# A change to a kernel

A Trainium2 kernel in raw Bass. Each change is traced through the code before it is run; then its result is given, and at the end why.

## The inputs

From the reference program:

~~~python
kernel_name = 'mk_metaformer_d1_conv_nhwc128_9d13c5'
~~~

The reference program's inputs, by name, type and shape:

~~~text
x: float32 [4, 256, 128, 128]
L0_conv_wq: float32 [256, 256]
L0_conv_wk: float32 [256, 256]
L0_conv_wv: float32 [256, 256]
L0_conv_wo: float32 [256, 256]
L0_conv_rq: float32 [16, 16, 128, 128]
L0_conv_rk: float32 [16, 16, 128, 128]
L0_conv_rv: float32 [16, 16, 128, 128]
L0_conv_Gq: float32 [16, 1, 1, 1]
L0_conv_Gk: float32 [16, 1, 1, 1]
L0_conv_Gv1: float32 [16, 1, 1, 1]
L0_conv_Gv2: float32 [16, 1, 1, 1]
L0_ffn_gate_w: float32 [64, 128]
L0_ffn_gate_b: float32 [64]
L0_ffn_weight1: float32 [64, 129, 512]
L0_ffn_weight2: float32 [64, 513, 128]
~~~

## The kernel

This version passes the check below. Parts that the changes do not touch are left out, as marked.

~~~python
from contextlib import ExitStack
import concourse.bass as bass
from concourse import mybir
P = 128
ALU = mybir.AluOpType
ACT = mybir.ActivationFunctionType
BF16 = mybir.dt.bfloat16
F32 = mybir.dt.float32
U32 = mybir.dt.uint32
AX_X = mybir.AxisListType.X
N, C, H, W = 4, 256, 128, 128
NH = 16
HD = C // NH
PIX = H * W
CHALF = C // P
EXPERTS, TOPK, HID = 64, 8, 512
CONV_EPS, TOKEN_EPS = 1e-6, 1e-5
ROOT = float(C) ** -0.25
BANK = 512
class Scope:
    def __init__(self, nc, ctx, phase):
        self.nc, self.ctx, self.phase = nc, ctx, phase
    def sb(self, name, shape, dt=F32):
        return self.ctx.enter_context(self.nc.sbuf_tensor(f"{self.phase}_{name}", shape, dt))
    def ps(self, name, shape, dt=F32):
        return self.ctx.enter_context(self.nc.psum_tensor(f"{self.phase}_{name}", shape, dt))
    def sem(self, name):
        return self.ctx.enter_context(self.nc.semaphore(f"{self.phase}_{name}"))
# ... lines 29 to 49 left out
        rv_loaded = [s.sem(f"rv_loaded{u}") for u in range(2)]
# ... lines 51 to 77 left out
        def _(act):
            with act.Fori(0, NH // 2) as i:
                for u in range(2):
                    act.wait_ge(rv_copied, 4 * (2 * i + u) + 8)
                    act.dma_start(d["rv_t"][bass.ds(2 * i + u, 1)].rearrange("h w x -> (h w) x"),
                                  rv_out[u][:, :, :].rearrange("w j c -> w (j c)")).then_inc(rv_stored[u], 16)
            for u in range(2):
                act.wait_ge(rv_stored[u], 16 * (NH // 2 + 1))
# ... lines 86 to 112 left out
        def _(pool):
            make_identity(pool, ident, ident_zero, ident_ready)
# ... lines 115 to 134 left out
ROWS = 8
CHUNK = ROWS * W
NCHUNK = N * PIX // CHUNK
GROUPS = CHALF * ROWS
class LayerNorm:
    TICKS = 8
# ... lines 141 to 187 left out
def project(nc, d):
    with ExitStack() as ctx:
        s = Scope(nc, ctx, "proj")
        TILES = 8
# ... lines 192 to 204 left out
        v_done, v_read = s.sem("v_done"), s.sem("v_read")
        stored = [s.sem(f"stored{u}") for u in range(2)]
        v_stored = [s.sem(f"v_stored{u}") for u in range(2)]
# ... lines 208 to 228 left out
                def normalise(m, v):
                    dve.wait_ge(x_loaded[v], 16 * m + 32 - 16 * v)
                    ln.mean_of(dve, x[v][:, :, :], m)
                    ln.centre(dve, x[v][:, :, :], m).then_inc(centred, 1)
                    ln.variance(dve, m)
                    dve.wait_ge(v_done, 4 * m + 4)
                    ln.scale(dve, xn[v][:, :, :].rearrange("c a (i w) -> c (a i) w", w=W), m).then_inc(xn_ready, 1)
# ... lines 236 to 254 left out
                def store(m, v):
                    act.wait_ge(qk_read, TILES * m + TILES + 4)
                    act.dma_start(d["qk"][:, bass.ds(m * CHUNK, CHUNK)].rearrange("(t o) x -> o t x", t=4), qk_out[v][:, :, :]).then_inc(stored[v], 16)
                    act.wait_ge(v_read, 4 * m + 8)
                    act.dma_start(d["v_t"][:, :, bass.ds(m * ROWS, ROWS), :].rearrange("h w i c -> w h (i c)"),
                                  v_out[v][:, :, :, :].rearrange("w h i c -> w h (i c)")).then_inc(v_stored[v], 16)
# ... lines 261 to 307 left out
IU = 64
HU = H // IU
UPH = N * HU
UNITS = NH * UPH
G = 4
JG = W // G
JB = BANK // IU
ROUNDS = JG // JB
PR = 8
PIECES = IU // PR
FILLS = IU // 16
QROWS = 32
QUARTERS = IU // QROWS
JT = 4 * JB
TILES_R = JG // JT
STORES_R = W // JT
def attend(nc, d):
    with ExitStack() as ctx:
        s = Scope(nc, ctx, "att")
        rs = s.sb("rs", [P, JG, W])
        gain = s.sb("gain", [P, 1])
        qk = s.sb("qk", [P, IU, JG])
        own_q = [s.sb(f"own_q{b}", [P, QROWS // G, W]) for b in range(2)]
        own_k = [s.sb(f"own_k{b}", [P, QROWS // G, W]) for b in range(2)]
        rv = s.sb("rv", [P, W, HD])
        vt = s.sb("vt", [P, IU, HD])
        scores = [s.sb(f"scores{v}", [P, IU, W]) for v in range(2)]
        att_v = [s.sb(f"att_v{b}", [P, 4, W]) for b in range(2)]
        att_r = s.sb("att_r", [P, IU, JT])
        negmax, total, inverse = ([s.sb(f"{n}{v}", [P, IU]) for v in range(2)] for n in ("negmax", "total", "inverse"))
        ps = s.ps("ps", [P, 8, BANK])
        rs_loaded, gain_loaded, rs_ready, qk_loaded, rv_loaded, v_loaded = (s.sem(n) for n in ("rs_loaded", "gain_loaded", "rs_ready", "qk_loaded", "rv_loaded", "v_loaded"))
        own_loaded = [s.sem(f"own_loaded{b}") for b in range(2)]
        rel_done, own_done, rel_read, added = (s.sem(n) for n in ("rel_done", "own_done", "rel_read", "added"))
        maxed, exped, summed, inverted, normed = (s.sem(n) for n in ("maxed", "exped", "summed", "inverted", "normed"))
        v_done, r_done, v_read, r_read = (s.sem(n) for n in ("v_done", "r_done", "v_read", "r_read"))
        v_stored = [s.sem(f"v_stored{b}") for b in range(2)]
        r_stored = s.sem("r_stored")
        block = ctx.enter_context(nc.Block())
        def steps(eng, step):
            step(0, 0, True, False, False)
            step(1, 1, True, True, False)
            with eng.Fori(1, UNITS // 2) as i:
                for v in range(2):
                    step(2 * i + v, v, True, True)
            step(UNITS, 0, False, True)
        def later(eng, semaphore, value):
            if not (isinstance(value, int) and value <= 0):
                eng.wait_ge(semaphore, value)
        @block.sync
        def _(sp):
            tables = (d["rq"], d["rk"])
            att_v_out = d["att_v"].rearrange("n c (i w) -> n c i w", w=W)
            def load_relative(h, u):
                later(sp, rel_done, ROUNDS * u)
                for g in range(G):
                    for t in range(2):
                        at = slice(32 * g + HD * t, 32 * g + HD * t + HD)
                        sp.dma_start(rs[at, :, :].rearrange("c j w -> c (j w)"),
                                     tables[t][:, bass.ds(h, 1), g * JG:(g + 1) * JG, :].rearrange("c h j w -> (c h) (j w)")).then_inc(rs_loaded, 16)
                        sp.dma_start(gain[at, :], d["gain_t"][t, bass.ds(h, 1)].to_broadcast([HD, 1])).then_inc(gain_loaded, 16)
            def load_qk(h, k, u):
                later(sp, rel_done, ROUNDS * u)
                pixel = (k // HU) * PIX + (k % HU) * IU * W
                for g in range(G):
                    sp.dma_start(qk[32 * g:32 * g + 32, :, :],
                                 d["qk"][bass.ds(h * 32, 32), pixel:pixel + IU * W].rearrange("r (i w) -> r i w", w=W)[:, :, g * JG:(g + 1) * JG]).then_inc(qk_loaded, 16)
            def load_own(h, k, u, q):
                later(sp, own_done, PIECES * u + (q - 1) * (PIECES // QUARTERS))
                pixel = (k // HU) * PIX + (k % HU) * IU * W + q * QROWS * W
                for t, tile in ((0, own_q), (1, own_k)):
                    for g in range(G):
                        rows = d["qk"][bass.ds(h * 32 + t * HD, HD), pixel:pixel + QROWS * W].rearrange("r (a x) -> r a x", a=QROWS // 16)
                        sp.dma_start(tile[q % 2][32 * g:32 * g + HD, :, :].rearrange("r (a i) w -> r a (i w)", i=4),
                                     rows[:, :, 4 * g * W:(4 * g + 4) * W]).then_inc(own_loaded[q % 2], 16)
            def load_v(h, k, u):
                later(sp, v_done, FILLS * u)
                row = (k // HU) * H + (k % HU) * IU
                sp.dma_start(vt[:, :, :].rearrange("w i c -> w (i c)"),
                             d["v_t"][bass.ds(h, 1), :, row:row + IU, :].rearrange("h w i c -> (h w) (i c)")).then_inc(v_loaded, 16)
            def load_rv(h, u):
                later(sp, r_done, FILLS * u)
                sp.dma_start(rv[:, :, :].rearrange("w j c -> w (j c)"), d["rv_t"][bass.ds(h, 1)].rearrange("h w x -> (h w) x")).then_inc(rv_loaded, 16)
            def store_v(h, k, u, b):
                sp.wait_ge(v_read, FILLS * u + b + 1)
                n, row = k // HU, (k % HU) * IU + 16 * b
                for g in range(G):
                    sp.dma_start(att_v_out[n, bass.ds(h * HD, HD), row:row + 16, :].rearrange("c (r g) w -> c r g w", g=G)[:, :, g, :],
                                 att_v[b % 2][32 * g:32 * g + HD, :, :]).then_inc(v_stored[b % 2], 16)
            def store_r(h, k, u, b):
                sp.wait_ge(r_read, FILLS * u + 4 * b + 4)
                n, row = k // HU, (k % HU) * IU
                for g in range(G):
                    sp.dma_start(d["att_r"][n, bass.ds(h * HD, HD), g * TILES_R + b, row:row + IU, :], att_r[32 * g:32 * g + HD, :, :]).then_inc(r_stored, 16)
            def unit(h, k, u, first, last):
                nh, nk = (h, k + 1) if k + 1 < UPH else (h + 1, 0)
                ph, pk = (h, k - 1) if k else (h - 1, UPH - 1)
                if not last:
                    if k == UPH - 1:
                        load_relative(nh, u + 1)
                    load_qk(nh, nk, u + 1)
                for q in range(QUARTERS):
                    if q + 2 < QUARTERS:
                        load_own(h, k, u, q + 2)
                    elif not last:
                        load_own(nh, nk, u + 1, q + 2 - QUARTERS)
                    if not first:
                        for b in range(q * PIECES // QUARTERS, min(FILLS, (q + 1) * PIECES // QUARTERS)):
                            store_v(ph, pk, u - 1, b)
                load_v(h, k, u - 1)
                if not first:
                    for b in range(TILES_R):
                        store_r(ph, pk, u - 1, b)
                if k == 0:
                    load_rv(h, u - 1)
            load_relative(0, 0)
            load_qk(0, 0, 0)
            for q in range(2):
                load_own(0, 0, 0, q)
            for k in range(UPH):
                unit(0, k, k, k == 0, False)
            with sp.Fori(1, NH - 1) as h:
                for k in range(UPH):
                    unit(h, k, UPH * h + k, False, False)
            for k in range(UPH):
                unit(NH - 1, k, UPH * (NH - 1) + k, False, k == UPH - 1)
            for b in range(FILLS):
                store_v(NH - 1, UPH - 1, UNITS - 1, b)
            for b in range(TILES_R):
                store_r(NH - 1, UPH - 1, UNITS - 1, b)
            for b in range(2):
                sp.wait_ge(v_stored[b], 64 * (FILLS // 2) * UNITS)
            sp.wait_ge(r_stored, 64 * TILES_R * UNITS)
        @block.tensor
        def _(pe):
            def relative(u, t):
                if t == 0:
                    pe.wait_ge(rs_ready, u // UPH + 1)
                    pe.wait_ge(qk_loaded, 64 * u + 64)
                    later(pe, added, PIECES * u)
                elif t == 1:
                    later(pe, r_read, FILLS * (u - 1))
                    later(pe, v_read, FILLS * (u - 1))
                else:
                    pe.wait_ge(rel_read, ROUNDS * u + t - 1)
                for jj in range(JB):
                    for g in range(G):
                        last = pe.matmul(ps[:, 4 * (t % 2) + g, jj * IU:(jj + 1) * IU], rs[32 * g:32 * g + 32, t * JB + jj, :],
                                         qk[32 * g:32 * g + 32, :, t * JB + jj], start=True, stop=True, tile_position=(32 * g, 0))
                last.then_inc(rel_done, 1)
            def own_scores(u, p):
                q = p // (PIECES // QUARTERS)
                if p % (PIECES // QUARTERS) == 0:
                    pe.wait_ge(own_loaded[q % 2], 128 * ((QUARTERS // 2) * u + q // 2 + 1))
                if p < 2:
                    pe.wait_ge(rel_read, ROUNDS * u + ROUNDS - 1)
                else:
                    pe.wait_ge(added, PIECES * u + p - 1)
                for r in range(4):
                    for gg in range(2):
                        g = 2 * (p % 2) + gg
                        at = ((p % (PIECES // QUARTERS)) // 2) * 4 + r
                        last = pe.matmul(ps[:, g, r * W:(r + 1) * W], own_k[q % 2][32 * g:32 * g + HD, at, :], own_q[q % 2][32 * g:32 * g + HD, at, :],
                                         start=True, stop=True, tile_position=(32 * g, 0))
                last.then_inc(own_done, 1)
            def sums_with_v(u, v, b):
                if b == 0:
                    pe.wait_ge(v_loaded, 16 * u + 16)
                if b < 4 and isinstance(u, int) and u == UNITS - 1:
                    pe.wait_ge(r_read, FILLS * u)
                elif b < 4:
                    pe.wait_ge(rel_read, ROUNDS * (u + 2))
                else:
                    pe.wait_ge(v_read, FILLS * u + b - 3)
                pe.wait_ge(normed, PIECES * u + 2 * b + 2)
                for r in range(4):
                    for g in range(G):
                        i = 16 * b + 4 * r + g
                        last = pe.matmul(ps[32 * g:32 * g + HD, 4 + b % 4, r * W:(r + 1) * W], vt[:, i, :], scores[v][:, i, :],
                                         start=True, stop=True, tile_position=(0, 32 * g))
                last.then_inc(v_done, 1)
            def sums_with_r(u, v, b):
                if b == 0:
                    pe.wait_ge(rv_loaded, (u // UPH) * 16 + 16)
                    pe.wait_ge(normed, PIECES * u + PIECES)
                if b < 4:
                    pe.wait_ge(v_read, FILLS * u + FILLS - 3 + b)
                else:
                    pe.wait_ge(r_read, FILLS * u + b - 3)
                for jj in range(JB):
                    for g in range(G):
                        last = pe.matmul(ps[32 * g:32 * g + HD, 4 + b % 4, jj * IU:(jj + 1) * IU], rv[:, g * JG + b * JB + jj, :], scores[v][:, :, g * JG + b * JB + jj],
                                         start=True, stop=True, tile_position=(0, 32 * g))
                last.then_inc(r_done, 1)
            def step(u, v, now, before, second=True):
                if now:
                    for t in range(ROUNDS):
                        relative(u, t)
                for p in range(PIECES):
                    if now:
                        own_scores(u, p)
                    if before and 1 <= p <= FILLS:
                        sums_with_v(u - 1, 1 - v, p - 1)
                    if before and p >= FILLS:
                        sums_with_r(u - 1, 1 - v, p - FILLS)
            steps(pe, step)
        @block.scalar
        def _(act):
            def read_relative(u, v, t):
                act.wait_ge(rel_done, ROUNDS * u + t + 1)
                if t == 0:
                    later(act, r_done, FILLS * (u - 1))
                for gg in range(2):
                    last = act.activation(scores[v][:, :, :].rearrange("w i (g j) -> w i g j", g=G)[:, :, 2 * gg:2 * gg + 2, t * JB:(t + 1) * JB],
                                          ps[:, 4 * (t % 2) + 2 * gg:4 * (t % 2) + 2 * gg + 2, :].rearrange("w g (j i) -> w i g j", i=IU), ACT.Copy)
                last.then_inc(rel_read, 1)
            def exp_piece(u, v, p):
                act.wait_ge(maxed, PIECES * u + p + 1)
                for r in range(PR):
                    i = p * PR + r
                    last = act.activation(scores[v][:, i, :], scores[v][:, i, :], ACT.Exp, bias=negmax[v][:, i:i + 1])
                last.then_inc(exped, 1)
            def read_r(u, b):
                act.wait_ge(r_done, FILLS * u + b + 1)
                if b % 4 == 0:
                    later(act, r_stored, 64 * (TILES_R * u + b // 4))
                act.activation(att_r[:, :, (b % 4) * JB:(b % 4 + 1) * JB], ps[:, 4 + b % 4, :].rearrange("p (j i) -> p i j", i=IU), ACT.Copy).then_inc(r_read, 1)
            LATE = 1
            def step(u, v, now, before, second=True):
                for t in range(ROUNDS):
                    if now:
                        read_relative(u, v, t)
                    if before and t == 1:
                        for p in range(PIECES - LATE, PIECES):
                            exp_piece(u - 1, 1 - v, p)
                for p in range(PIECES - LATE):
                    if now:
                        exp_piece(u, v, p)
                    if before and p >= PIECES - FILLS + 1:
                        read_r(u - 1, p - (PIECES - FILLS + 1))
                if before:
                    for b in range(FILLS - LATE - 1, FILLS):
                        read_r(u - 1, b)
            steps(act, step)
        @block.vector
        def _(dve):
            def sums(u, v, p):
                rows = slice(p * PR, (p + 1) * PR)
                dve.wait_ge(exped, PIECES * u + p + 1)
                dve.tensor_reduce(total[v][:, rows], scores[v][:, rows, :], AX_X, ALU.add).then_inc(summed, 1)
                dve.wait_ge(summed, PIECES * u + p + 1)
                dve.reciprocal(inverse[v][:, rows], total[v][:, rows]).then_inc(inverted, 1)
            def read_v(u, b):
                dve.wait_ge(v_done, FILLS * u + b + 1)
                later(dve, v_stored[b % 2], 64 * ((FILLS // 2) * u + b // 2))
                dve.tensor_copy(att_v[b % 2][:, :, :].rearrange("p r w -> p (r w)"), ps[:, 4 + b % 4, :]).then_inc(v_read, 1)
            def add(u, v, p):
                rows = slice(p * PR, (p + 1) * PR)
                dve.wait_ge(own_done, PIECES * u + p + 1)
                if p == 0:
                    dve.wait_ge(rel_read, ROUNDS * u + ROUNDS)
                dve.tensor_tensor(scores[v][:, rows, :], ps[:, 2 * (p % 2):2 * (p % 2) + 2, :].rearrange("w b (i j) -> w (b i) j", j=W), scores[v][:, rows, :], ALU.add).then_inc(added, 1)
            def largest(u, v, p):
                rows = slice(p * PR, (p + 1) * PR)
                dve.wait_ge(added, PIECES * u + p + 1)
                dve.tensor_reduce(negmax[v][:, rows], scores[v][:, rows, :], AX_X, ALU.max, negate=True).then_inc(maxed, 1)
            EARLY = PIECES // 8
            def step(u, v, now, before, second=True):
                for p in range(PIECES):
                    if now:
                        add(u, v, p)
                        if p:
                            largest(u, v, p - 1)
                    if before and 2 <= p < FILLS + 2:
                        read_v(u - 1, p - 2)
                    if now and p >= PIECES - EARLY:
                        sums(u, v, p - (PIECES - EARLY))
                if now:
                    largest(u, v, PIECES - 1)
                    for p in range(EARLY, PIECES):
                        sums(u, v, p)
            steps(dve, step)
        @block.gpsimd
        def _(pool):
            def scale_relative(h):
                pool.wait_ge(rs_loaded, 128 * h + 128)
                pool.wait_ge(gain_loaded, 128 * h + 128)
                pool.tensor_tensor(rs[:, :, :], rs[:, :, :], gain[:, :].unsqueeze(2).broadcast_to([P, JG, W]), ALU.mult).then_inc(rs_ready, 1)
            def normalise(u, v, p):
                rows = slice(p * PR, (p + 1) * PR)
                pool.wait_ge(inverted, PIECES * u + p + 1)
                pool.tensor_tensor(scores[v][:, rows, :], scores[v][:, rows, :], inverse[v][:, rows].unsqueeze(2).broadcast_to([P, PR, W]),
                                   ALU.mult).then_inc(normed, 1)
            def head(h, last):
                for k in range(UPH):
                    for p in range(PIECES):
                        if k == UPH - 1 and p == PIECES // 2 and not last:
                            scale_relative(h + 1)
                        normalise(UPH * h + k, k % 2, p)
            scale_relative(0)
# ... lines 608 to 610 left out
def combine(nc, d):
    with ExitStack() as ctx:
        s = Scope(nc, ctx, "comb")
        PER = H // ROWS
# ... lines 615 to 643 left out
        DMAS = 2 + 2 + 2
        def images(eng, body, after=None):
# ... lines 646 to 678 left out
        def _(pool):
            make_identity(pool, ident, ident_zero, ident_ready)
            pool.sem_inc(att_ready, 4)
            with pool.Fori(0, N * PER // 2) as i:
                for u in range(2):
                    k = 2 * i + u
                    pool.wait_ge(loaded[u], i * 16 * DMAS + 16 * DMAS)
                    pool.wait_ge(y_done, 4 * k + 4)
                    for a in range(CHALF):
                        pool.tensor_tensor(att[u][:, a, :].rearrange("c (i g j) -> c i g j", i=ROWS, g=STORES_R),
                                           sum_v[u][:, a, :].rearrange("c (i g j) -> c i g j", i=ROWS, g=STORES_R),
                                           sum_r[u][:, a].rearrange("c g i j -> c i g j"), ALU.add).then_inc(att_ready, 1)
# ... lines 691 to 807 left out
SLOTS = N * TOPK // 2
COLS = TOPK // 2
TOKENS = N * C * H
SKIP = 2 * TOKENS
def experts(nc, d):
    with ExitStack() as ctx:
        s = Scope(nc, ctx, "exp")
        GE = 8
        HC = HID // P
# ... lines 817 to 835 left out
        rows = s.sb("rows", [P, SLOTS, W])
# ... lines 837 to 841 left out
        earlier = s.sb("earlier", [P, COLS, COLS * P])
# ... lines 843 to 908 left out
        def _(dve):
# ... lines 910 to 986 left out
            GROUPS_E = EXPERTS // GE
# ... lines 988 to 1006 left out
        def _(act):
            act.wait_ge(m["offs"], 3)
            act.activation(expo[:, :, :], off[:, :, :], ACT.Exp).then_inc(m["expd"], 1)
            ln.square(act, m["centred"], 1)
            ln.root(act, 0)
            with act.Fori(0, EXPERTS // GE // 2) as i:
                for u in range(2):
                    act.wait_ge(m["hid_biased"], 2 * i + u + 1)
                    act.activation(hid[u][:, :, :], hid_in[u][:, :, :], ACT.Gelu).then_inc(m["hid_ready"], 1)
# ... lines 1016 to 1065 left out
PHASES = (prepare, project, attend, combine, experts)
def build(nc, d, phases=PHASES):
    def scratch(name, shape, dt=F32):
        d[name] = nc.dram_tensor(name, shape, dt, kind="Internal").ap()
# ... lines 1070 to 1081 left out
_INS = ["x", "L0_conv_wq", "L0_conv_wk", "L0_conv_wv", "L0_conv_wo", "L0_conv_rq", "L0_conv_rk", "L0_conv_rv",
        "L0_conv_Gq", "L0_conv_Gk", "L0_conv_Gv1", "L0_conv_Gv2",
        "L0_ffn_gate_w", "L0_ffn_gate_b", "L0_ffn_weight1", "L0_ffn_weight2"]
def kernel(**inputs):
# ... lines 1086 to 1091 left out
    for name in _INS:
# ... lines 1093 to 1095 left out
        d[short] = nc.dram_tensor(f"in_{name}_dram", a.shape, _mybir.dt.from_np(a.dtype), kind="ExternalInput").ap()
    d["out"] = nc.dram_tensor("out_0_dram", (N, C, H, W), F32, kind="ExternalOutput").ap()
# ... lines 1098 to 1101 left out
~~~

## The check

Each version is built for the chip and then run in the instruction-level simulator with its race detector on. The run must end, and the outputs must be finite and agree with the reference within bounds. A version can fail by a data race, a semaphore race, a deadlock, NaN or inf, wrong values, a read of memory that it has not written, or a refusal by the build. The simulator fills memory that was never written with NaN and refuses most reads of bytes that still belong to an earlier tile.

## Change 1, to the kernel above

~~~diff
--- before.py
+++ after.py
@@ -309,6 +309,7 @@
 HU = H // IU
 UPH = N * HU
 UNITS = NH * UPH
+BUFS = 4
 G = 4
 JG = W // G
 JB = BANK // IU
@@ -316,210 +317,240 @@
 PR = 8
 PIECES = IU // PR
 FILLS = IU // 16
-QROWS = 32
-QUARTERS = IU // QROWS
-JT = 4 * JB
-TILES_R = JG // JT
+HROWS = IU // 2
+JT = JG
 STORES_R = W // JT
 def attend(nc, d):
     with ExitStack() as ctx:
         s = Scope(nc, ctx, "att")
         rs = s.sb("rs", [P, JG, W])
         gain = s.sb("gain", [P, 1])
-        qk = s.sb("qk", [P, IU, JG])
-        own_q = [s.sb(f"own_q{b}", [P, QROWS // G, W]) for b in range(2)]
-        own_k = [s.sb(f"own_k{b}", [P, QROWS // G, W]) for b in range(2)]
+        qk = [s.sb(f"qk{b}", [P, IU, JG]) for b in range(2)]
+        own = [s.sb(f"own{b}", [P, 2, HROWS // G, W]) for b in range(2)]
         rv = s.sb("rv", [P, W, HD])
         vt = s.sb("vt", [P, IU, HD])
-        scores = [s.sb(f"scores{v}", [P, IU, W]) for v in range(2)]
-        att_v = [s.sb(f"att_v{b}", [P, 4, W]) for b in range(2)]
+        scores = [s.sb(f"scores{v}", [P, IU, W]) for v in range(BUFS)]
+        att_v = s.sb("att_v", [P, FILLS, 4, W])
         att_r = s.sb("att_r", [P, IU, JT])
-        negmax, total, inverse = ([s.sb(f"{n}{v}", [P, IU]) for v in range(2)] for n in ("negmax", "total", "inverse"))
+        negmax, total, inverse = ([s.sb(f"{n}{v}", [P, IU]) for v in range(BUFS)] for n in ("negmax", "total", "inverse"))
         ps = s.ps("ps", [P, 8, BANK])
-        rs_loaded, gain_loaded, rs_ready, qk_loaded, rv_loaded, v_loaded = (s.sem(n) for n in ("rs_loaded", "gain_loaded", "rs_ready", "qk_loaded", "rv_loaded", "v_loaded"))
+        rs_loaded = [s.sem(f"rs_loaded{a}") for a in range(2)]
+        rs_ready = [s.sem(f"rs_ready{a}") for a in range(2)]
+        qk_loaded = [s.sem(f"qk_loaded{b}") for b in range(2)]
         own_loaded = [s.sem(f"own_loaded{b}") for b in range(2)]
+        gain_loaded, rv_loaded, v_loaded = (s.sem(n) for n in ("gain_loaded", "rv_loaded", "v_loaded"))
         rel_done, own_done, rel_read, added = (s.sem(n) for n in ("rel_done", "own_done", "rel_read", "added"))
         maxed, exped, summed, inverted, normed = (s.sem(n) for n in ("maxed", "exped", "summed", "inverted", "normed"))
-        v_done, r_done, v_read, r_read = (s.sem(n) for n in ("v_done", "r_done", "v_read", "r_read"))
-        v_stored = [s.sem(f"v_stored{b}") for b in range(2)]
-        r_stored = s.sem("r_stored")
+        v_done, r_done, v_read_act, v_read_dve, r_read = (s.sem(n) for n in ("v_done", "r_done", "v_read_act", "v_read_dve", "r_read"))
+        v_stored, r_stored = s.sem("v_stored"), s.sem("r_stored")
         block = ctx.enter_context(nc.Block())
-        def steps(eng, step):
-            step(0, 0, True, False, False)
-            step(1, 1, True, True, False)
-            with eng.Fori(1, UNITS // 2) as i:
-                for v in range(2):
-                    step(2 * i + v, v, True, True)
-            step(UNITS, 0, False, True)
         def later(eng, semaphore, value):
             if not (isinstance(value, int) and value <= 0):
                 eng.wait_ge(semaphore, value)
+        def units(eng, unit):
+            for u in range(BUFS):
+                unit(u, u, u == 0, False, False)
+            with eng.Fori(1, UNITS // BUFS - 1) as i:
+                for v in range(BUFS):
+                    unit(BUFS * i + v, v, False, False, False)
+            for v in range(BUFS):
+                unit(UNITS - BUFS + v, v, False, v == BUFS - 1, False)
+            unit(UNITS, 0, False, True, True)
         @block.sync
         def _(sp):
             tables = (d["rq"], d["rk"])
             att_v_out = d["att_v"].rearrange("n c (i w) -> n c i w", w=W)
-            def load_relative(h, u):
-                later(sp, rel_done, ROUNDS * u)
+            def load_relative(h, a):
                 for g in range(G):
                     for t in range(2):
                         at = slice(32 * g + HD * t, 32 * g + HD * t + HD)
-                        sp.dma_start(rs[at, :, :].rearrange("c j w -> c (j w)"),
-                                     tables[t][:, bass.ds(h, 1), g * JG:(g + 1) * JG, :].rearrange("c h j w -> (c h) (j w)")).then_inc(rs_loaded, 16)
+                        j = g * JG + a * (JG // 2)
+                        sp.dma_start(rs[at, a * (JG // 2):(a + 1) * (JG // 2), :].rearrange("c j w -> c (j w)"),
+                                     tables[t][:, bass.ds(h, 1), j:j + JG // 2, :].rearrange("c h j w -> (c h) (j w)")).then_inc(rs_loaded[a], 16)
+            def load_gain(h):
+                for g in range(G):
+                    for t in range(2):
+                        at = slice(32 * g + HD * t, 32 * g + HD * t + HD)
                         sp.dma_start(gain[at, :], d["gain_t"][t, bass.ds(h, 1)].to_broadcast([HD, 1])).then_inc(gain_loaded, 16)
-            def load_qk(h, k, u):
-                later(sp, rel_done, ROUNDS * u)
+            def load_qk(h, k):
                 pixel = (k // HU) * PIX + (k % HU) * IU * W
                 for g in range(G):
-                    sp.dma_start(qk[32 * g:32 * g + 32, :, :],
-                                 d["qk"][bass.ds(h * 32, 32), pixel:pixel + IU * W].rearrange("r (i w) -> r i w", w=W)[:, :, g * JG:(g + 1) * JG]).then_inc(qk_loaded, 16)
-            def load_own(h, k, u, q):
-                later(sp, own_done, PIECES * u + (q - 1) * (PIECES // QUARTERS))
-                pixel = (k // HU) * PIX + (k % HU) * IU * W + q * QROWS * W
-                for t, tile in ((0, own_q), (1, own_k)):
+                    sp.dma_start(qk[k % 2][32 * g:32 * g + 32, :, :],
+                                 d["qk"][bass.ds(h * 32, 32), pixel:pixel + IU * W].rearrange("r (i w) -> r i w", w=W)[:, :, g * JG:(g + 1) * JG]).then_inc(qk_loaded[k % 2], 16)
+            def load_own(h, k, half):
+                pixel = (k // HU) * PIX + (k % HU) * IU * W + half * HROWS * W
+                for t in range(2):
                     for g in range(G):
-                        rows = d["qk"][bass.ds(h * 32 + t * HD, HD), pixel:pixel + QROWS * W].rearrange("r (a x) -> r a x", a=QROWS // 16)
-                        sp.dma_start(tile[q % 2][32 * g:32 * g + HD, :, :].rearrange("r (a i) w -> r a (i w)", i=4),
-                                     rows[:, :, 4 * g * W:(4 * g + 4) * W]).then_inc(own_loaded[q % 2], 16)
-            def load_v(h, k, u):
-                later(sp, v_done, FILLS * u)
+                        rows = d["qk"][bass.ds(h * 32 + t * HD, HD), pixel:pixel + HROWS * W].rearrange("r (a x) -> r a x", a=HROWS // 16)
+                        sp.dma_start(own[half][32 * g:32 * g + HD, t, :, :].rearrange("r (a i) w -> r a (i w)", i=4),
+                                     rows[:, :, 4 * g * W:(4 * g + 4) * W]).then_inc(own_loaded[half], 16)
+            def load_v(h, k):
                 row = (k // HU) * H + (k % HU) * IU
                 sp.dma_start(vt[:, :, :].rearrange("w i c -> w (i c)"),
                              d["v_t"][bass.ds(h, 1), :, row:row + IU, :].rearrange("h w i c -> (h w) (i c)")).then_inc(v_loaded, 16)
-            def load_rv(h, u):
-                later(sp, r_done, FILLS * u)
+            def load_rv(h):
                 sp.dma_start(rv[:, :, :].rearrange("w j c -> w (j c)"), d["rv_t"][bass.ds(h, 1)].rearrange("h w x -> (h w) x")).then_inc(rv_loaded, 16)
-            def store_v(h, k, u, b):
-                sp.wait_ge(v_read, FILLS * u + b + 1)
-                n, row = k // HU, (k % HU) * IU + 16 * b
+            def store(h, k, u):
+                n, row = k // HU, (k % HU) * IU
+                sp.wait_ge(v_read_act, 2 * u + 2)
+                sp.wait_ge(v_read_dve, 2 * u + 2)
                 for g in range(G):
-                    sp.dma_start(att_v_out[n, bass.ds(h * HD, HD), row:row + 16, :].rearrange("c (r g) w -> c r g w", g=G)[:, :, g, :],
-                                 att_v[b % 2][32 * g:32 * g + HD, :, :]).then_inc(v_stored[b % 2], 16)
-            def store_r(h, k, u, b):
-                sp.wait_ge(r_read, FILLS * u + 4 * b + 4)
-                n, row = k // HU, (k % HU) * IU
+                    sp.dma_start(att_v_out[n, bass.ds(h * HD, HD), row:row + IU, :].rearrange("c (x g) w -> c x g w", g=G)[:, :, g, :],
+                                 att_v[32 * g:32 * g + HD, :, :, :].rearrange("c b r w -> c (b r) w")).then_inc(v_stored, 16)
+                sp.wait_ge(r_read, FILLS * u + FILLS)
                 for g in range(G):
-                    sp.dma_start(d["att_r"][n, bass.ds(h * HD, HD), g * TILES_R + b, row:row + IU, :], att_r[32 * g:32 * g + HD, :, :]).then_inc(r_stored, 16)
-            def unit(h, k, u, first, last):
-                nh, nk = (h, k + 1) if k + 1 < UPH else (h + 1, 0)
-                ph, pk = (h, k - 1) if k else (h - 1, UPH - 1)
-                if not last:
-                    if k == UPH - 1:
-                        load_relative(nh, u + 1)
-                    load_qk(nh, nk, u + 1)
-                for q in range(QUARTERS):
-                    if q + 2 < QUARTERS:
-                        load_own(h, k, u, q + 2)
-                    elif not last:
-                        load_own(nh, nk, u + 1, q + 2 - QUARTERS)
-                    if not first:
-                        for b in range(q * PIECES // QUARTERS, min(FILLS, (q + 1) * PIECES // QUARTERS)):
-                            store_v(ph, pk, u - 1, b)
-                load_v(h, k, u - 1)
-                if not first:
-                    for b in range(TILES_R):
-                        store_r(ph, pk, u - 1, b)
-                if k == 0:
-                    load_rv(h, u - 1)
-            load_relative(0, 0)
-            load_qk(0, 0, 0)
-            for q in range(2):
-                load_own(0, 0, 0, q)
+                    sp.dma_start(d["att_r"][n, bass.ds(h * HD, HD), g, row:row + IU, :], att_r[32 * g:32 * g + HD, :, :]).then_inc(r_stored, 16)
+            def before(h, k, ago):
+                return (h, k - ago) if k >= ago else (h - 1, k - ago + UPH)
+            def after(h, k, ahead):
+                return (h, k + ahead) if k + ahead < UPH else (h + 1, k + ahead - UPH)
+            def unit(h, k, u, started, left):
+                if started >= 1:
+                    sp.wait_ge(own_done, PIECES * u)
+                    load_own(h, k, 1)
+                if started >= 2:
+                    store(*before(h, k, 2), u - 2)
+                if started >= 1:
+                    ph, pk = before(h, k, 1)
+                    later(sp, v_done, FILLS * (u - 1))
+                    load_v(ph, pk)
+                    if pk == 0:
+                        later(sp, r_done, FILLS * (u - 1))
+                        load_rv(ph)
+                if left >= 2:
+                    sp.wait_ge(rel_done, ROUNDS * u + ROUNDS)
+                    load_qk(*after(h, k, 2))
+                fresh = left >= 2 and k == UPH - 2
+                if fresh:
+                    load_gain(h + 1)
+                    sp.wait_ge(rel_done, ROUNDS * u + ROUNDS + ROUNDS // 2)
+                    load_relative(h + 1, 0)
+                if left >= 1:
+                    sp.wait_ge(own_done, PIECES * u + PIECES // 2)
+                    load_own(*after(h, k, 1), 0)
+                if fresh:
+                    sp.wait_ge(rel_done, ROUNDS * u + 2 * ROUNDS)
+                    load_relative(h + 1, 1)
+            load_gain(0)
+            for a in range(2):
+                load_relative(0, a)
+            for k in range(2):
+                load_qk(0, k)
+            for half in range(2):
+                load_own(0, 0, half)
             for k in range(UPH):
-                unit(0, k, k, k == 0, False)
+                unit(0, k, k, k, 2)
             with sp.Fori(1, NH - 1) as h:
                 for k in range(UPH):
-                    unit(h, k, UPH * h + k, False, False)
+                    unit(h, k, UPH * h + k, 2, 2)
             for k in range(UPH):
-                unit(NH - 1, k, UPH * (NH - 1) + k, False, k == UPH - 1)
-            for b in range(FILLS):
-                store_v(NH - 1, UPH - 1, UNITS - 1, b)
-            for b in range(TILES_R):
-                store_r(NH - 1, UPH - 1, UNITS - 1, b)
-            for b in range(2):
-                sp.wait_ge(v_stored[b], 64 * (FILLS // 2) * UNITS)
-            sp.wait_ge(r_stored, 64 * TILES_R * UNITS)
+                unit(NH - 1, k, UPH * (NH - 1) + k, 2, UPH - 1 - k)
+            store(NH - 1, UPH - 2, UNITS - 2)
+            sp.wait_ge(v_done, FILLS * (UNITS - 1))
+            load_v(NH - 1, UPH - 1)
+            store(NH - 1, UPH - 1, UNITS - 1)
+            sp.wait_ge(v_stored, 64 * UNITS)
+            sp.wait_ge(r_stored, 64 * UNITS)
         @block.tensor
         def _(pe):
-            def relative(u, t):
+            def relative(u, b, t):
                 if t == 0:
-                    pe.wait_ge(rs_ready, u // UPH + 1)
-                    pe.wait_ge(qk_loaded, 64 * u + 64)
-                    later(pe, added, PIECES * u)
-                elif t == 1:
-                    later(pe, r_read, FILLS * (u - 1))
-                    later(pe, v_read, FILLS * (u - 1))
+                    pe.wait_ge(qk_loaded[b], 64 * (u // 2) + 64)
+                    later(pe, r_read, FILLS * (u - 2))
+                    later(pe, v_read_act, 2 * (u - 2))
+                    later(pe, v_read_dve, 2 * (u - 2))
                 else:
-                    pe.wait_ge(rel_read, ROUNDS * u + t - 1)
+                    pe.wait_ge(rel_read, ROUNDS * u + t)
+                if t % (ROUNDS // 2) == 0:
+                    pe.wait_ge(rs_ready[t // (ROUNDS // 2)], u // UPH + 1)
                 for jj in range(JB):
                     for g in range(G):
-                        last = pe.matmul(ps[:, 4 * (t % 2) + g, jj * IU:(jj + 1) * IU], rs[32 * g:32 * g + 32, t * JB + jj, :],
-                                         qk[32 * g:32 * g + 32, :, t * JB + jj], start=True, stop=True, tile_position=(32 * g, 0))
+                        last = pe.matmul(ps[:, 4 + g, jj * IU:(jj + 1) * IU], rs[32 * g:32 * g + 32, t * JB + jj, :],
+                                         qk[b][32 * g:32 * g + 32, :, t * JB + jj], start=True, stop=True, tile_position=(32 * g, 0))
                 last.then_inc(rel_done, 1)
             def own_scores(u, p):
-                q = p // (PIECES // QUARTERS)
-                if p % (PIECES // QUARTERS) == 0:
-                    pe.wait_ge(own_loaded[q % 2], 128 * ((QUARTERS // 2) * u + q // 2 + 1))
-                if p < 2:
-                    pe.wait_ge(rel_read, ROUNDS * u + ROUNDS - 1)
-                else:
-                    pe.wait_ge(added, PIECES * u + p - 1)
+                half, block16 = p // (PIECES // 2), (p % (PIECES // 2)) // 2
+                if p % (PIECES // 2) == 0:
+                    pe.wait_ge(own_loaded[half], 128 * u + 128)
+                later(pe, added, PIECES * u + p - 1)
                 for r in range(4):
                     for gg in range(2):
                         g = 2 * (p % 2) + gg
-                        at = ((p % (PIECES // QUARTERS)) // 2) * 4 + r
-                        last = pe.matmul(ps[:, g, r * W:(r + 1) * W], own_k[q % 2][32 * g:32 * g + HD, at, :], own_q[q % 2][32 * g:32 * g + HD, at, :],
+                        at = block16 * 4 + r
+                        last = pe.matmul(ps[:, g, r * W:(r + 1) * W], own[half][32 * g:32 * g + HD, 1, at, :], own[half][32 * g:32 * g + HD, 0, at, :],
                                          start=True, stop=True, tile_position=(32 * g, 0))
                 last.then_inc(own_done, 1)
-            def sums_with_v(u, v, b):
+            def sums_with_v(u, v, b, bank):
                 if b == 0:
                     pe.wait_ge(v_loaded, 16 * u + 16)
-                if b < 4 and isinstance(u, int) and u == UNITS - 1:
-                    pe.wait_ge(r_read, FILLS * u)
-                elif b < 4:
-                    pe.wait_ge(rel_read, ROUNDS * (u + 2))
-                else:
-                    pe.wait_ge(v_read, FILLS * u + b - 3)
                 pe.wait_ge(normed, PIECES * u + 2 * b + 2)
                 for r in range(4):
                     for g in range(G):
                         i = 16 * b + 4 * r + g
-                        last = pe.matmul(ps[32 * g:32 * g + HD, 4 + b % 4, r * W:(r + 1) * W], vt[:, i, :], scores[v][:, i, :],
+                        last = pe.matmul(ps[32 * g:32 * g + HD, bank, r * W:(r + 1) * W], vt[:, i, :], scores[v][:, i, :],
                                          start=True, stop=True, tile_position=(0, 32 * g))
                 last.then_inc(v_done, 1)
-            def sums_with_r(u, v, b):
+            def sums_with_r(u, v, b, bank):
                 if b == 0:
                     pe.wait_ge(rv_loaded, (u // UPH) * 16 + 16)
                     pe.wait_ge(normed, PIECES * u + PIECES)
-                if b < 4:
-                    pe.wait_ge(v_read, FILLS * u + FILLS - 3 + b)
-                else:
-                    pe.wait_ge(r_read, FILLS * u + b - 3)
                 for jj in range(JB):
                     for g in range(G):
-                        last = pe.matmul(ps[32 * g:32 * g + HD, 4 + b % 4, jj * IU:(jj + 1) * IU], rv[:, g * JG + b * JB + jj, :], scores[v][:, :, g * JG + b * JB + jj],
+                        last = pe.matmul(ps[32 * g:32 * g + HD, bank, jj * IU:(jj + 1) * IU], rv[:, g * JG + b * JB + jj, :], scores[v][:, :, g * JG + b * JB + jj],
                                          start=True, stop=True, tile_position=(0, 32 * g))
                 last.then_inc(r_done, 1)
-            def step(u, v, now, before, second=True):
-                if now:
-                    for t in range(ROUNDS):
-                        relative(u, t)
-                for p in range(PIECES):
-                    if now:
-                        own_scores(u, p)
-                    if before and 1 <= p <= FILLS:
-                        sums_with_v(u - 1, 1 - v, p - 1)
-                    if before and p >= FILLS:
-                        sums_with_r(u - 1, 1 - v, p - FILLS)
-            steps(pe, step)
+            def unit(u, v, first, last, gone):
+                ahead, o = not last, (v + 1) % 2
+                if not gone:
+                    own_scores(u, 0)
+                    if ahead:
+                        relative(u + 1, o, 0)
+                    own_scores(u, 1)
+                    if ahead:
+                        relative(u + 1, o, 1)
+                    own_scores(u, 2)
+                    own_scores(u, 3)
+                    if ahead:
+                        relative(u + 1, o, 2)
+                    own_scores(u, 4)
+                    own_scores(u, 5)
+                    if ahead:
+                        relative(u + 1, o, 3)
+                    own_scores(u, 6)
+                    own_scores(u, 7)
+                if not first:
+                    b = (v - 1) % BUFS
+                    if ahead:
+                        pe.wait_ge(rel_read, ROUNDS * (u + 2))
+                    else:
+                        pe.wait_ge(v_read_act, 2 * (u - 1))
+                        pe.wait_ge(v_read_dve, 2 * (u - 1))
+                        pe.wait_ge(r_read, FILLS * (u - 1))
+                    sums_with_v(u - 1, b, 0, 4)
+                    sums_with_r(u - 1, b, 0, 5)
+                    sums_with_r(u - 1, b, 1, 6)
+                    sums_with_v(u - 1, b, 1, 7)
+                    pe.wait_ge(v_read_act, 2 * (u - 1) + 1)
+                    sums_with_v(u - 1, b, 2, 4)
+                    pe.wait_ge(r_read, FILLS * (u - 1) + 1)
+                    sums_with_r(u - 1, b, 2, 5)
+                    pe.wait_ge(r_read, FILLS * (u - 1) + 2)
+                    sums_with_r(u - 1, b, 3, 6)
+                    pe.wait_ge(v_read_dve, 2 * (u - 1) + 1)
+                    sums_with_v(u - 1, b, 3, 7)
+            for t in range(ROUNDS):
+                relative(0, 0, t)
+            units(pe, unit)
         @block.scalar
         def _(act):
             def read_relative(u, v, t):
                 act.wait_ge(rel_done, ROUNDS * u + t + 1)
                 if t == 0:
-                    later(act, r_done, FILLS * (u - 1))
+                    later(act, r_done, FILLS * (u - BUFS + 1))
+                    later(act, v_done, FILLS * (u - BUFS + 1))
                 for gg in range(2):
                     last = act.activation(scores[v][:, :, :].rearrange("w i (g j) -> w i g j", g=G)[:, :, 2 * gg:2 * gg + 2, t * JB:(t + 1) * JB],
-                                          ps[:, 4 * (t % 2) + 2 * gg:4 * (t % 2) + 2 * gg + 2, :].rearrange("w g (j i) -> w i g j", i=IU), ACT.Copy)
+                                          ps[:, 4 + 2 * gg:4 + 2 * gg + 2, :].rearrange("w g (j i) -> w i g j", i=IU), ACT.Copy)
                 last.then_inc(rel_read, 1)
             def exp_piece(u, v, p):
                 act.wait_ge(maxed, PIECES * u + p + 1)
@@ -527,28 +558,53 @@
                     i = p * PR + r
                     last = act.activation(scores[v][:, i, :], scores[v][:, i, :], ACT.Exp, bias=negmax[v][:, i:i + 1])
                 last.then_inc(exped, 1)
-            def read_r(u, b):
+            def read_v(u, b, bank):
+                act.wait_ge(v_done, FILLS * u + b + 1)
+                if b == 0:
+                    later(act, v_stored, 64 * u)
+                act.activation(att_v[:, b].rearrange("p r w -> p (r w)"), ps[:, bank, :], ACT.Copy).then_inc(v_read_act, 1)
+            def read_r(u, b, bank):
                 act.wait_ge(r_done, FILLS * u + b + 1)
-                if b % 4 == 0:
-                    later(act, r_stored, 64 * (TILES_R * u + b // 4))
-                act.activation(att_r[:, :, (b % 4) * JB:(b % 4 + 1) * JB], ps[:, 4 + b % 4, :].rearrange("p (j i) -> p i j", i=IU), ACT.Copy).then_inc(r_read, 1)
-            LATE = 1
-            def step(u, v, now, before, second=True):
-                for t in range(ROUNDS):
-                    if now:
-                        read_relative(u, v, t)
-                    if before and t == 1:
-                        for p in range(PIECES - LATE, PIECES):
-                            exp_piece(u - 1, 1 - v, p)
-                for p in range(PIECES - LATE):
-                    if now:
-                        exp_piece(u, v, p)
-                    if before and p >= PIECES - FILLS + 1:
-                        read_r(u - 1, p - (PIECES - FILLS + 1))
-                if before:
-                    for b in range(FILLS - LATE - 1, FILLS):
-                        read_r(u - 1, b)
-            steps(act, step)
+                if b == 0:
+                    later(act, r_stored, 64 * u)
+                act.activation(att_r[:, :, b * JB:(b + 1) * JB], ps[:, bank, :].rearrange("p (j i) -> p i j", i=IU), ACT.Copy).then_inc(r_read, 1)
+            def unit(u, v, first, last, gone):
+                b, o = (v - 1) % BUFS, (v + 1) % BUFS
+                if not first:
+                    exp_piece(u - 1, b, 6)
+                if not last:
+                    read_relative(u + 1, o, 0)
+                if not first:
+                    exp_piece(u - 1, b, 7)
+                if not last:
+                    read_relative(u + 1, o, 1)
+                if not gone:
+                    exp_piece(u, v, 0)
+                if not last:
+                    read_relative(u + 1, o, 2)
+                if not gone:
+                    exp_piece(u, v, 1)
+                if not last:
+                    read_relative(u + 1, o, 3)
+                if not gone:
+                    exp_piece(u, v, 2)
+                    exp_piece(u, v, 3)
+                if not first:
+                    read_v(u - 1, 0, 4)
+                    read_r(u - 1, 0, 5)
+                if not gone:
+                    exp_piece(u, v, 4)
+                if not first:
+                    read_r(u - 1, 1, 6)
+                    read_v(u - 1, 2, 4)
+                if not gone:
+                    exp_piece(u, v, 5)
+                if not first:
+                    read_r(u - 1, 2, 5)
+                    read_r(u - 1, 3, 6)
+            for t in range(ROUNDS):
+                read_relative(0, 0, t)
+            units(act, unit)
         @block.vector
         def _(dve):
             def sums(u, v, p):
@@ -557,10 +613,11 @@
                 dve.tensor_reduce(total[v][:, rows], scores[v][:, rows, :], AX_X, ALU.add).then_inc(summed, 1)
                 dve.wait_ge(summed, PIECES * u + p + 1)
                 dve.reciprocal(inverse[v][:, rows], total[v][:, rows]).then_inc(inverted, 1)
-            def read_v(u, b):
+            def read_v(u, b, bank):
                 dve.wait_ge(v_done, FILLS * u + b + 1)
-                later(dve, v_stored[b % 2], 64 * ((FILLS // 2) * u + b // 2))
-                dve.tensor_copy(att_v[b % 2][:, :, :].rearrange("p r w -> p (r w)"), ps[:, 4 + b % 4, :]).then_inc(v_read, 1)
+                if b == 1:
+                    later(dve, v_stored, 64 * u)
+                dve.tensor_copy(att_v[:, b].rearrange("p r w -> p (r w)"), ps[:, bank, :]).then_inc(v_read_dve, 1)
             def add(u, v, p):
                 rows = slice(p * PR, (p + 1) * PR)
                 dve.wait_ge(own_done, PIECES * u + p + 1)
@@ -571,28 +628,54 @@
                 rows = slice(p * PR, (p + 1) * PR)
                 dve.wait_ge(added, PIECES * u + p + 1)
                 dve.tensor_reduce(negmax[v][:, rows], scores[v][:, rows, :], AX_X, ALU.max, negate=True).then_inc(maxed, 1)
-            EARLY = PIECES // 8
-            def step(u, v, now, before, second=True):
-                for p in range(PIECES):
-                    if now:
-                        add(u, v, p)
-                        if p:
-                            largest(u, v, p - 1)
-                    if before and 2 <= p < FILLS + 2:
-                        read_v(u - 1, p - 2)
-                    if now and p >= PIECES - EARLY:
-                        sums(u, v, p - (PIECES - EARLY))
-                if now:
-                    largest(u, v, PIECES - 1)
-                    for p in range(EARLY, PIECES):
-                        sums(u, v, p)
-            steps(dve, step)
+            def unit(u, v, first, last, gone):
+                b = (v - 1) % BUFS
+                if not first:
+                    sums(u - 1, b, 4)
+                if not gone:
+                    add(u, v, 0)
+                    add(u, v, 1)
+                if not first:
+                    sums(u - 1, b, 5)
+                if not gone:
+                    largest(u, v, 0)
+                    add(u, v, 2)
+                if not first:
+                    sums(u - 1, b, 6)
+                if not gone:
+                    add(u, v, 3)
+                    largest(u, v, 1)
+                    add(u, v, 4)
+                if not first:
+                    sums(u - 1, b, 7)
+                if not gone:
+                    add(u, v, 5)
+                    largest(u, v, 2)
+                    sums(u, v, 0)
+                    largest(u, v, 3)
+                    sums(u, v, 1)
+                    largest(u, v, 4)
+                    add(u, v, 6)
+                    add(u, v, 7)
+                    largest(u, v, 5)
+                    largest(u, v, 6)
+                if not first:
+                    read_v(u - 1, 1, 7)
+                if not gone:
+                    sums(u, v, 2)
+                    sums(u, v, 3)
+                if not first:
+                    read_v(u - 1, 3, 7)
+                if not gone:
+                    largest(u, v, 7)
+            units(dve, unit)
         @block.gpsimd
         def _(pool):
-            def scale_relative(h):
-                pool.wait_ge(rs_loaded, 128 * h + 128)
+            def scale_relative(h, a):
+                half = slice(a * (JG // 2), (a + 1) * (JG // 2))
+                pool.wait_ge(rs_loaded[a], 128 * h + 128)
                 pool.wait_ge(gain_loaded, 128 * h + 128)
-                pool.tensor_tensor(rs[:, :, :], rs[:, :, :], gain[:, :].unsqueeze(2).broadcast_to([P, JG, W]), ALU.mult).then_inc(rs_ready, 1)
+                pool.tensor_tensor(rs[:, half, :], rs[:, half, :], gain[:, :].unsqueeze(2).broadcast_to([P, JG // 2, W]), ALU.mult).then_inc(rs_ready[a], 1)
             def normalise(u, v, p):
                 rows = slice(p * PR, (p + 1) * PR)
                 pool.wait_ge(inverted, PIECES * u + p + 1)
@@ -601,10 +684,11 @@
             def head(h, last):
                 for k in range(UPH):
                     for p in range(PIECES):
-                        if k == UPH - 1 and p == PIECES // 2 and not last:
-                            scale_relative(h + 1)
-                        normalise(UPH * h + k, k % 2, p)
-            scale_relative(0)
+                        if k == UPH - 2 and not last and p in (2, 4):
+                            scale_relative(h + 1, p // 2 - 1)
+                        normalise(UPH * h + k, k % BUFS, p)
+            for a in range(2):
+                scale_relative(0, a)
             with pool.Fori(0, NH - 1) as h:
                 head(h, False)
             head(NH - 1, True)
~~~

### Trace

1. Hunks, in order.
 - Constants: `BUFS = 4`; `HROWS = 32`; `JT = JG = 32`; `QROWS`, `QUARTERS`, `TILES_R` go. ROUNDS=4, PIECES=8, FILLS=4, UPH=8, UNITS=128 stay.
 - Buffers: two `qk`, `own[half]` holding q and k, four `scores`/`negmax`/`total`/`inverse`, one `att_v` of four fills.
 - Semaphores: `rs_loaded`, `rs_ready`, `qk_loaded` in pairs; `v_read` split by engine; `v_stored` single.
 - `units`: 0..3, Fori 4..123, 124..127, then a drain at 128.
 - SP: new order of loads, one `store` per unit.
 - PE: own scores in banks 0-3, relative in 4-7 one unit ahead, sums of unit u-1 in 4-7.
 - ACT, DVE: new interleavings, and ACT reads v fills 0 and 2. Pool: `rs` scaled by halves.

2. Space, per partition: rs 16384, qk 16384, own 16384, rv 8192, vt 4096, scores 131072, att_v 8192, att_r 8192, small vectors 12*256=3072, gain 4. The sum is 211972 bytes. The Trainium skill's SBUF page gives 224-16, about 208 KiB = 212992. Something under 1020 bytes remains, enough for padding of `gain`. `build` is partly left out, so anything else living at that moment is unseen. The printed tensors fit.

3. Shapes and names. Old TILES_R was 32/32=1, so `g * TILES_R + b` equals the new `g`, and `STORES_R` stays 4. In `own`, piece p reads `at = block16*4+r` of group g=2*(p%2)+gg: row half*32+16*block16+4g+r. For p=3 that is 16+8+4gg+r = 24..31, piece 3's rows. Index 1 is k as stationary and index 0 is q, as loaded with `t`. In `att_v`, i=16b+4r+g gives x=i//4=4b+r, which is `(b r)` in the store. Correct.

4. Counts of loads. qk: 4*16=64 per load, two buffers; PE waits `64 * (u // 2) + 64`, so u=5 needs 192, the third load of buffer 1 (units 1,3,5). own: 8 DMAs, 128 per unit per half. rs and gain: 128 per head. v_stored and r_stored: 64 per unit. Can two loads share a semaphore in flight? The qk reload follows `rel_done, ROUNDS*u+ROUNDS`, which PE reaches only past the previous full wait; own follows `own_done` likewise. No mixing.

5. WAR on loads. `load_own(h,k,1)` follows own_done 8u, unit u-1 wholly done; half 0 of u+1 follows 8u+4. Unit 0 has both halves preloaded. `load_v` for u-1 follows v_done 4(u-1), sums of u-2 done. `load_rv` at k=1 follows r_done 4(u-1). rs half 0 holds columns 0..15, read by rounds 0 and 1; at u=8h+6 it is reloaded after rel_done 4u+6, when unit 8h+7's rounds 0 and 1 are done; half 1 after 4u+8. Gain is overwritten after unit 8h+6's relative matmuls, which needed both `rs_ready` of head h. All closed.

6. PSUM banks 0-3: own piece p waits `added >= 8u+p-1`, i.e. piece p-2, the last user of its pair. For u=0, p=0 and 1 skip on virgin banks. For p=0, u=1 the value 7 covers piece 6 of unit 0. Row tile 32g always writes bank g, so different row tiles never share a bank.

7. PSUM banks 4-7: relative(u+1,0) waits r_read and v_read counts of units up to u-2, whose sums ran in PE unit u-1. Rounds 1..3 wait `rel_read, 4(u+1)+t`. Sums of u-1 wait `rel_read, 4(u+2)`. Then v0→4, r0→5, r1→6, v1→7; v2→4 after ACT's first v read, r2→5 and r3→6 after r_read +1 and +2, v3→7 after DVE's first. At u=127 and 128 the else branch waits for reads of units through u-2. Could ACT and DVE meet in a bank? ACT reads 4,5,6 for sums, DVE only 7; ACT's relative read of 7 is separated from DVE's by PE waits both ways. No collision.

8. Unwritten PSUM: sums write 16 partitions of each quadrant while copies read 128. Relative wrote all 128 partitions and 512 columns of each bank earlier, so data is finite there, and the stores take only `32*g:32*g+HD`.

9. Scores reuse. `read_relative(u, ...)` waits r_done and v_done `4*(u-3)`, all sums through u-4, the last readers of slot u%4. u=4 waits 4; u=3 skips. `negmax` slot: DVE already waited exped of u-4. `inverse` and `total`: Pool's normed leads to PE r_done, ACT rel_read, then DVE add. Pool's `k % BUFS` equals u%4 as 8 divides by 4.

10. Order of counters. DVE issues adds 0..7 and largest 0..7 in order; sums go (u-1,4..7) then (u,0..3). ACT exps go (u-1,6),(u-1,7),(u,0..5). PE's v_done order 0,1,2,3 matches the two readers' thresholds. Same-count waits hold.

11. Deadlock, steady unit u. PE own0, then rel(u+1,0) needs of ACT and DVE only the previous unit's reads. ACT exp(u-1,6) needs largest 6, issued before unit u-1's read_v; rr0 then lets rel1 and own2 go. exp(u-1,7) needs the last DVE instruction of unit u-1; rr1 lets rel2 and own4 go. DVE reaches add4, sums(u-1,7), add5. exp(u,0) needs largest 0, rr2 lets rel3 and own6 go; exp(u,1) needs largest 1, rr3 opens the sums. own7 needs add5. DVE's add6 and add7 come before read_v(1), so PE is not held.

12. Could read_v(1) hold DVE against ACT? PE v1 follows r0, needing normed 8u, from sums(u-1,7), already issued on DVE. PE v3 needs r_read +2; ACT's read_r(1) stands behind exp(u,4), needing largest 4, already issued. DVE's sums(u,3) needs exp(u,3), which precedes ACT's read_v. Largest 7 comes last and exp(u,7) belongs to the next unit. No cycle.

13. SP and Pool. SP in unit u stores u-2, finished in compute unit u-1, before `load_v(u-1)`, which PE needs only in its unit u sums. ACT's `v_stored, 64*(u-1)` is met by that store. Pool's scale at k=6, p=2 and 4 needs rel_done 4u+6 and 4u+8, reached in PE unit u without normalise(u); the needed normed 8u was already given. Closed.

14. Ends. Unit 0 does no own load, k=1 loads v and rv, k=2 stores unit 0. In the last head left=7-k: k=5 loads the last qk, k=6 has no fresh load, k=7 nothing. Then store(126), v_done 508, load_v(127), store(127); drain buffer (0-1)%4=3=127%4. Final waits 8192 each agree.

15. Nothing stays open but the 1020-byte margin. The riskiest new access is relative(u+1) writing banks 4-7 just used by sums; `later(pe, r_read, FILLS * (u - 2))` and the two v_read waits close it. The forecast is a pass.

Verdict before the run: it passes the check (chance of passing: 87 in 100).

### Result

The version failed with a data race.

~~~text
PsumBankConflict: PSUM bank conflict (core 0): Activation READ(att_ps) and the earlier PE WRITE(att_ps) both use PSUM bank 4, partitions 0-31, and nothing orders them: the earlier instruction is PE instruction #2457 and engine Activation is only synchronized with PE instructions through #2448.
Prior Instruction I-3308 :  PE Matmult wait:S[att_rs_ready0]>=1 out=[dt.float32@att_ps_set+2048:[[4096, 128], [1, 64]]] in=[dt.float32@att_qk1_set:[[2048, 32], [32, 64]], dt.float32@att_rs_set:[[4096, 32], [1, 128]]] start_tensor_calc=True stop_tensor_calc=True tile_size=(32, 128) tile_position=(0, 0) 
Current Instruction I-8403 : ACT Activation wait:S[att_rel_done]>=4 out=[dt.float32@att_scores0_set+24:[[8192, 128], [128, 64], [32, 2], [1, 8]]] in=[dt.float32@att_ps_set+2048:[[4096, 128], [1, 64], [64, 16]], 0, 1, 0] func=ActivationFunctionType.Copy 
~~~

## Trying a fix

ACT's `read_relative(0, 0, 3)`, behind `rel_done` >= 4, reads bank 4. PE #2457 is the first matmul of `relative(1, 1, 0)`: #2448 ends round 3 of unit 0, and `own_scores(0, 0)` issues #2449 to #2456. The change put every round into banks 4-7, yet round 0 waits only for sum reads, and at u=1 those counts are not positive, so `later` skips them. Steady units rely on `rel_read, ROUNDS * (u + 2)` before the sums, which PE unit 0 skips as `first`. Hence `relative(2, 0, 0)`, run in PE unit 1, also lacks a wait for unit 1's round 3. Round 0 must wait until every earlier relative read is done, `rel_read` >= 4u; a wait inside `relative` covers both places.

~~~diff
--- before.py
+++ after.py
@@ -460,6 +460,5 @@
                     later(pe, v_read_act, 2 * (u - 2))
                     later(pe, v_read_dve, 2 * (u - 2))
-                else:
-                    pe.wait_ge(rel_read, ROUNDS * u + t)
+                later(pe, rel_read, ROUNDS * u + t)
                 if t % (ROUNDS // 2) == 0:
                     pe.wait_ge(rs_ready[t // (ROUNDS // 2)], u // UPH + 1)
~~~

Units 1 and 2 now wait for 4 and 8 relative reads before round 0; `relative(0, 0, 0)` skips the value 0. ACT reaches read 4 in its prologue and read 8 after `exp_piece(0, 0, 1)`, neither needing the blocked matmuls, so no cycle appears. From unit 3 the sums already imply the wait. No space or count changes. The remaining risk is another fault hidden behind this early one; the recounted loads, banks and slots show none. Chance of passing: 89 in 100.

The patched version passed the check.

The pass bears out the missing `rel_read` order and shows no second fault in the simulator; the patched version was not run on a chip. The patch cures both places, units 1 and 2, and gives up no part of the change; from unit 3 on the added wait repeats an order already there. One wording is too narrow: "round 0 waits only for sum reads" omits `qk_loaded` and `rs_ready`, though neither covers ACT's read of round 3.

## Why change 1 failed

The rule: two engines' accesses to one PSUM bank and 32-partition quadrant must be ordered, by a direct wait or through a chain of waits; here PE's rewrite must come after ACT's read. The message and the Trainium skill's PSUM page agree on it. A chip could go wrong too: the PSUM page says such an overlap in time raises `PSUM_COLLISION` and spoils data, and round 3 could be overwritten unread. The earlier kernel alternated banks and waited `added, PIECES * u`, reached only once `rel_read` had come to ROUNDS * u.

The trace in hindsight. Step 7 missed the hole. Its line "relative(u+1,0) waits r_read and v_read counts of units up to u-2" is right as a formula, but the step did not run the first trips or ask which wait covers the previous unit's round 3, although step 6 had checked where `later` skips. Its wait `rel_read, 4(u+2)` before the sums protects the steady loop, but for `relative(2, ...)` it comes too late: its predecessor `relative(1, ., 3)` had waited only for 7, so 8 was missing there as well. The failing run stopped before that second place; the patched version orders it too.

Step 15 then named those skipped waits as the closing line, and its "Nothing stays open but the 1020-byte margin" was false. Step 11 checked progress only. Step 14 is also loose: unit 0 does call `load_own(*after(h, k, 1), 0)`, and k=7 still loads its own half 1, stores and loads v.

To carry over. When a pipeline reuses the same PSUM banks one unit ahead, evaluate each guarded wait for the first units, where `later` drops it and `if not first` skips blocks, and check that some remaining wait covers the last reader of the previous round.
